# A change to a kernel

A Trainium2 kernel in raw Bass. Each change is traced through the code before it is run; then its result is given, and at the end why.

## The inputs

From the reference program:

~~~python
kernel_name = 'mk_decoder_preln_d1_seqx_r8_6d1da4'
~~~

The reference program's inputs, by name, type and shape:

~~~text
x: float32 [4, 512, 128]
ctx_1024: float32 [4, 77, 128]
mask_BxS2_ik0: int32 [4, 77]
L0_attn_Wq: float32 [128, 128]
L0_attn_bq: float32 [128]
L0_attn_Wk: float32 [128, 128]
L0_attn_bk: float32 [128]
L0_attn_Wv: float32 [128, 128]
L0_attn_bv: float32 [128]
L0_attn_Wo: float32 [128, 128]
L0_attn_bo: float32 [128]
L0_xattn_Wq: float32 [128, 128]
L0_xattn_bq: float32 [128]
L0_xattn_Wk: float32 [128, 128]
L0_xattn_bk: float32 [128]
L0_xattn_Wv: float32 [128, 128]
L0_xattn_bv: float32 [128]
L0_ffn_gate_weight: float32 [8, 128]
L0_ffn_w_gate: float32 [8, 64, 128]
L0_ffn_w_up: float32 [8, 64, 128]
L0_ffn_w_down: float32 [8, 128, 64]
L0_ffn_ws_gate: float32 [128, 128]
L0_ffn_ws_up: float32 [128, 128]
L0_ffn_ws_down: float32 [128, 128]
~~~

## The kernel

This version passes the check below. Parts that the changes do not touch are left out, as marked.

~~~python
import struct
from contextlib import ExitStack
import concourse.bass as bass
from concourse import mybir
ALU = mybir.AluOpType
ACT = mybir.ActivationFunctionType
AX_X = mybir.AxisListType.X
F32 = mybir.dt.float32
BF16 = mybir.dt.bfloat16
I32 = mybir.dt.int32
U32 = mybir.dt.uint32
P = 128
B = 4
# ... lines 14 to 19 left out
FC = 5
# ... lines 21 to 23 left out
KM = 96
KS = ROWX + NPART
KMX = ROWX + NPART
KSX = ROWX + 2 * NPART
SCALE = float(DK) ** -0.5
# ... lines 29 to 34 stand in the diff
PIECES = ([[(g, 0, 0)] for g in range(4)]
          + [[(g, 1, 0), (g, 3, 384)] for g in range(4)]
          + [[(0, 2, 0), (1, 2, 256)], [(2, 2, 0), (3, 2, 256)]])
SETS = [(0, 4), (4, 8), (8, 10)]
GROUPS = [(half, e) for half in range(2) for e in range(2)]
TPG = len(PIECES)
TILES = TPG * len(GROUPS)
POOL_TILES = (0, 5, 9)
def head(half, e, g):
    return 8 * half + 2 * g + e
def on_pool(t):
    return t % TPG in POOL_TILES
def applied_before(t, pool):
    return sum(on_pool(x) == pool for x in range(t + 1))
POOL_N, DVE_N = applied_before(TILES - 1, True), applied_before(TILES - 1, False)
def decoder_layer(nc, x, ctx_in, mask, wq, wk, wv, wo, wxq, wxk, wxv, bias_cols, bias_rows,
                  wg, wu, wd, gate, ident, diag, decay, sel, iota, out):
    x_v = x.rearrange("b (t p) d -> b p t d", p=P)
    out_v = out.rearrange("b (t p) d -> b p t d", p=P)
    ctx = ExitStack()
    with ctx:
# ... lines 56 to 62 stand in the diff
        mask_scr = nc.dram_tensor("mask_scr", (NPART, B, P), BF16, kind="Internal").ap()
        mx_scr = nc.dram_tensor("mx_scr", (NPART * H, N), BF16, kind="Internal").ap()
        mxx_scr = nc.dram_tensor("mxx_scr", (NPART * H, N), BF16, kind="Internal").ap()
        kx_scr = nc.dram_tensor("kx_scr", (NPART, P, NK), BF16, kind="Internal").ap()
        w_sb = sb("w_sb", [P, 7, P])
# ... lines 68 to 70 left out
        wg_sb = sb("wg_sb", [P, FC * P])
        wu_sb = sb("wu_sb", [P, FC * P])
        wd_sb = sb("wd_sb", [P, FC, P])
# ... lines 74 to 85 left out
        mask_i = sb("mask_i", [B, NK], I32)
        mask_s = sb("mask_s", [B, 2, P])
        mask_b = sb("mask_b", [B, NPART, P], BF16)
# ... lines 89 to 110 left out
        at = sb("at", [P, NT, P])
# ... lines 112 to 153 left out
        hm = sb("hm", [P, FC, N])
        yo = sb("yo", [P, NT, P])
        bank = [ctx.enter_context(nc.psum_tensor(f"bank{i}", [P, N], F32)) for i in range(8)]
# ... lines 157 to 159 left out
        c_bank = bank[5:7]
        x_bank = bank[7]
        w_in = sem("w_in")
        mask_in = sem("mask_in")
        set_up = sem("set_up")
        mask_ready = sem("mask_ready")
# ... lines 166 to 171 stand in the diff
        s_tr = sem("s_tr")
        s_proj = sem("s_proj")
        s_split = sem("s_split")
        scr_out = sem("scr_out")
        stack_in = sem("stack_in")
        max_ready = sem("max_ready")
        mb_free = [sem("mb_free0"), sem("mb_free1")]
        mx_split = sem("mx_split")
        mx_tr = sem("mx_tr")
        max_row = sem("max_row")
        sc_ready = sem("sc_ready")
        exp_done = sem("exp_done")
        dec_dve = sem("dec_dve")
        dec_pool = sem("dec_pool")
        pv_done = sem("pv_done")
        sb_free = sem("sb_free")
        n_tr = sem("n_tr")
        s_norm = sem("s_norm")
        ctx_in_s = sem("ctx_in_s")
        x_ln = sem("x_ln")
        x_rstd = sem("x_rstd")
        c_ready = sem("c_ready")
        c_free = [sem("c_free0"), sem("c_free1")]
        x_split = sem("x_split")
        xscr_out = sem("xscr_out")
        xk_in = sem("xk_in")
        xq_in = sem("xq_in")
        xmx_split = sem("xmx_split")
        xmax_row = sem("xmax_row")
        xpv_done = sem("xpv_done")
        xb_ready = sem("xb_ready")
        xb_free = sem("xb_free")
        x_norm = sem("x_norm")
        g_sig = sem("g_sig")
        g_step = sem("g_step")
        tanh_done = sem("tanh_done")
        gate_done = sem("gate_done")
# ... lines 209 to 214 stand in the diff
        def _(sp):
            sp.dma_start(mask_i[:, :], mask).then_inc(mask_in, 16)
            for i, w in enumerate((wq, wk, wv, wo, wxq, wxk, wxv)):
                sp.dma_start(w_sb[:, i, :], w).then_inc(w_in, 16)
            for i in range(4):
# ... lines 220 to 228 left out
            sp.dma_start(dec[:, 2, 256:512], decay[:, 0:256]).then_inc(w_in, 16)
            sp.dma_start(sel_f[:, :, :], sel).then_inc(w_in, 16)
            sp.dma_start(iota_sb[:, :], iota).then_inc(w_in, 16)
            sp.dma_start(gate_sb[:, :], gate).then_inc(w_in, 16)
            sp.dma_start(wd_sb[:, :, :], wd.rearrange("c f h -> f c h")).then_inc(w_in, 16)
# ... lines 234 to 248 stand in the diff
                        sp.dma_start(Qs[row:row + DK, :, :],
                                     q_scr[i].rearrange("(h d) t -> d h t", d=DK)).then_inc(stack_in, 16)
# ... lines 251 to 295 stand in the diff
            sp.dma_start(mask_scr.rearrange("i b k -> b i k"), mask_b[:, :, :]).then_inc(mask_out, 16)
            sp.wait_ge(mask_out, 16)
            with sp.Fori(0, B) as b:
                load_x(b)
                load_ctx(b)
                s_dmas(b)
                s_max_rows(b)
                mask_row(b)
                x_keys(b)
# ... lines 305 to 311 stand in the diff
                pool.memset(stack[0:ROWX, :, :].bitcast(F32), 0.0)
            pool.memset(Vs[:, :, :, :], 0.0)
            pool.memset(Vx[:, :, :], 0.0)
            pool.memset(combT[:, :], 0.0)
            for part in (mx_part, mxx_part, comb_part):
                pool.memset(part[:, :, :, :], 0.0)
            pool.memset(eps_sb[:, :], EPS)
            pool.memset(half_pow[:, :], -0.5).then_inc(preset, 1)
            pool.wait_ge(preset, 1)
            for e in range(2):
                pool.memset(Vs[:, :, e:H:2, 16 + 8 * e:24 + 8 * e], 1.0)
                pool.memset(Vx[:, e:H:2, 16 + 8 * e:24 + 8 * e], 1.0).then_inc(preset, 1)
# ... lines 324 to 347 stand in the diff
                s_norm_step(b)
                decay_tiles(b)
                x_norm_step(b, 0)
                x_norm_step(b, 1)
        @block.scalar
        def _(act):
            act.wait_ge(w_in, 16 * N_W)
# ... lines 355 to 434 stand in the diff
                s_max_row(b)
                s_exps(b)
                s_at(b)
                c_keys(b)
# ... lines 439 to 443 left out
        def _(dve):
# ... lines 445 to 465 left out
            dve.tensor_copy(sel_b[:, :, :], sel_f[:, :, :]).then_inc(set_up, 1)
            def carry(i):
                dve.memset(spare[0:1, i:i + 1], 0.0)
            def norm(src, st, m, r, dst, steps, at, scale_sem, scale_at):
# ... lines 470 to 504 stand in the diff
                    for t in range(NT):
                        last = dve.tensor_tensor(Vs[:, t, e:H:2, DK * e:DK * e + DK], src[:, t], bv, ALU.add)
# ... lines 507 to 545 stand in the diff
                                             v[:, :, DK * e:DK * e + DK].rearrange("p (t g) d -> p t g d", g=4),
                                             d[:, :, e:e + 1].rearrange("p (t g) o -> p t g o", g=4)
                                             .broadcast_to([P, NT, 4, DK]), ALU.mult)
                last.then_inc(free, 1)
# ... lines 550 to 657 stand in the diff
                s_front(b)
                s_max(b)
                s_decay(b)
                s_tail(b)
# ... lines 662 to 665 left out
                routing(b)
                experts(b)
        @block.tensor
        def _(pe):
# ... lines 670 to 701 stand in the diff
                last.then_inc(mx_tr, 1)
# ... lines 703 to 711 stand in the diff
                    last = mm(sc_bank[t % 2][:, c:c + w], Ks[0:KS, h, P * kt:P * kt + P],
                              Qs[0:KS, h, P * kt:N])
                last.then_inc(sc_ready, 1)
# ... lines 715 to 724 stand in the diff
                    w = N - P * kt
                    last = mm(s_bank[32 * g:32 * g + 32, P * kt:N], Vs[:, kt, h, :], Ps[:, i, c:c + w],
                              start=(e == 0 and kt == 0), stop=(e == 1 and kt == 2))
# ... lines 728 to 785 stand in the diff
                            u = 17 + 4 * s + g
                            ps = c_use(b, u)
                            h = head(s // 2, s % 2, g)
# ... lines 789 to 839 stand in the diff
                                  start=c == 0, stop=c == FC - 1)
                last.then_inc(down_done, 1)
            pe.wait_ge(w_in, 16 * N_W)
            pe.wait_ge(mask_in, 48)
            pe.wait_ge(preset, 3)
            pe.wait_ge(set_up, 1)
# ... lines 846 to 852 stand in the diff
                            s_scores(b, TPG * (s // 3) + i)
                    if s:
                        s_values(b, s - 1)
                s_tail(b)
# ... lines 857 to 861 left out
def kernel(**inputs):
# ... lines 863 to 891 left out
    out = nc.dram_tensor("out", (B, N, P), F32, kind="ExternalOutput").ap()
    decoder_layer(nc, out=out, **args)
    return run(nc, [arrays], core_ids=[0]).results[0]["out"]
~~~

## The check

Each version is built for the chip and then run in the instruction-level simulator with its race detector on. The run must end, and the outputs must be finite and agree with the reference within bounds. A version can fail by a data race, a semaphore race, a deadlock, NaN or inf, wrong values, a read of memory that it has not written, or a refusal by the build. The simulator fills memory that was never written with NaN and refuses most reads of bytes that still belong to an earlier tile.

## Change 1, to the kernel above

~~~diff
--- before.py
+++ after.py
@@ -29,6 +29,7 @@
 EPS = 1e-5
 ROUTE = 2.5
 TWO_ONES = struct.unpack("f", struct.pack("I", 0x3F803F80))[0]
+START = 1
 FAR = -1e30
 MAX_TILES = [(qt, h, n) for qt in range(NT) for n in [4 // (qt + 1) if qt < 2 else 1] for h in range(0, H, n)]
 XMAX_TILES = [(qt, h, n) for qt in range(NT) for h, n in ((0, 6), (6, 5), (11, 5))]
@@ -56,7 +57,10 @@
         def sb(name, shape, dt=F32):
             return ctx.enter_context(nc.sbuf_tensor(name, shape, dt))
         def sem(name):
-            return ctx.enter_context(nc.semaphore(name))
+            s = ctx.enter_context(nc.semaphore(name))
+            counted.append(s)
+            return s
+        counted = []
         q_scr = nc.dram_tensor("q_scr", (NPART, P, N), BF16, kind="Internal").ap()
         k_scr = nc.dram_tensor("k_scr", (NPART, P, N), BF16, kind="Internal").ap()
         qx_scr = nc.dram_tensor("qx_scr", (NPART, P, N), BF16, kind="Internal").ap()
@@ -166,6 +170,7 @@
         mask_out = sem("mask_out")
         preset = sem("preset")
         mask_rows = sem("mask_rows")
+        counted.clear()
         x_in = sem("x_in")
         s_ln = sem("s_ln")
         s_rstd = sem("s_rstd")
@@ -209,6 +214,11 @@
         down_done = sem("down_done")
         y_ready = sem("y_ready")
         y_out = sem("y_out")
+        with nc.Block() as start:
+            @start.sync
+            def _(sp):
+                for s in counted:
+                    sp.sem_inc(s, START)
         N_W = 7 + 4 + 3 + 11
         block = ctx.enter_context(nc.Block())
         @block.sync
@@ -234,15 +244,15 @@
             sp.dma_start(wg_sb[:, :], wg).then_inc(mask_in, 16)
             sp.dma_start(wu_sb[:, :], wu).then_inc(mask_in, 16)
             def load_x(b):
-                sp.wait_ge(s_ln, 3 * b)
-                sp.wait_ge(s_rstd, 3 * b)
+                sp.wait_ge(s_ln, START + 3 * b)
+                sp.wait_ge(s_rstd, START + 3 * b)
                 sp.dma_start(xin[:, :, :], x_v[b]).then_inc(x_in, 16)
             def s_dmas(b):
-                sp.wait_ge(sc_ready, TILES * b)
-                sp.wait_ge(s_split, 6 * b + 6)
+                sp.wait_ge(sc_ready, START + TILES * b)
+                sp.wait_ge(s_split, START + 6 * b + 6)
                 sp.dma_start(q_scr.rearrange("i r t -> r i t"), q_part[:, :, :]).then_inc(scr_out, 16)
                 sp.dma_start(k_scr.rearrange("i r t -> r i t"), k_part[:, :, :]).then_inc(scr_out, 16)
-                sp.wait_ge(scr_out, 32 * b + 32)
+                sp.wait_ge(scr_out, START + 32 * b + 32)
                 for i in range(NPART):
                     for r in range(NPART):
                         row = DK * (NPART * i + r)
@@ -251,45 +261,45 @@
                         sp.dma_start(Ks[row:row + DK, :, :],
                                      k_scr[r].rearrange("(h d) t -> d h t", d=DK)).then_inc(stack_in, 16)
             def s_max_rows(b):
-                sp.wait_ge(sb_free, 7 * b + 1)
+                sp.wait_ge(sb_free, START + 7 * b + 1)
                 sp.dma_start(mx_scr, mxT[:, :]).then_inc(max_row, 16)
-                sp.wait_ge(max_row, 32 * b + 16)
+                sp.wait_ge(max_row, START + 32 * b + 16)
                 sp.dma_start(Qs[ROWX:ROWX + NPART, :, :], mx_scr.rearrange("(i h) t -> i h t", h=H)).then_inc(max_row, 16)
             def load_ctx(b):
-                sp.wait_ge(c_ready, 44 * b)
+                sp.wait_ge(c_ready, START + 44 * b)
                 sp.dma_start(cin[:, :], ctx_in[b]).then_inc(ctx_in_s, 16)
             def mask_row(b):
-                sp.wait_ge(xpv_done, 4 * b)
+                sp.wait_ge(xpv_done, START + 4 * b)
                 for i in range(NPART):
                     sp.dma_start(Kx[ROWX + i:ROWX + i + 1, :, :],
                                  mask_scr[i:i + 1, bass.ds(b, 1), :].broadcast_to([1, H, P]))\
                       .then_inc(mask_rows, 16)
             def x_keys(b):
-                sp.wait_ge(x_split, 6 * b + 3)
+                sp.wait_ge(x_split, START + 6 * b + 3)
                 sp.dma_start(kx_scr.rearrange("i r t -> r i t"), kx_part[:, :, :]).then_inc(xscr_out, 16)
-                sp.wait_ge(xscr_out, 32 * b + 16)
+                sp.wait_ge(xscr_out, START + 32 * b + 16)
                 for i in range(NPART):
                     for r in range(NPART):
                         row = DK * (NPART * i + r)
                         sp.dma_start(Kx[row:row + DK, :, 0:NK],
                                      kx_scr[r].rearrange("(h d) t -> d h t", d=DK)).then_inc(xk_in, 16)
             def x_queries(b):
-                sp.wait_ge(x_split, 6 * b + 6)
+                sp.wait_ge(x_split, START + 6 * b + 6)
                 sp.dma_start(qx_scr.rearrange("i r t -> r i t"), qx_part[:, :, :]).then_inc(xscr_out, 16)
-                sp.wait_ge(xscr_out, 32 * b + 32)
+                sp.wait_ge(xscr_out, START + 32 * b + 32)
                 for i in range(NPART):
                     for r in range(NPART):
                         row = DK * (NPART * i + r)
                         sp.dma_start(Qx[row:row + DK, :, :],
                                      qx_scr[i].rearrange("(h d) t -> d h t", d=DK)).then_inc(xq_in, 16)
             def x_max_rows(b):
-                sp.wait_ge(xb_free, 7 * b + 1)
+                sp.wait_ge(xb_free, START + 7 * b + 1)
                 sp.dma_start(mxx_scr, mxxT[:, :]).then_inc(xmax_row, 16)
-                sp.wait_ge(xmax_row, 32 * b + 16)
+                sp.wait_ge(xmax_row, START + 32 * b + 16)
                 sp.dma_start(Qx[ROWX + NPART:ROWX + 2 * NPART, :, :], mxx_scr.rearrange("(i h) t -> i h t", h=H))\
                   .then_inc(xmax_row, 16)
             def store_y(b):
-                sp.wait_ge(y_ready, b + 1)
+                sp.wait_ge(y_ready, START + b + 1)
                 sp.dma_start(out_v[b], yo[:, :, :]).then_inc(y_out, 16)
             sp.wait_ge(preset, 1)
             sp.wait_ge(mask_ready, 6)
@@ -305,7 +315,7 @@
                 x_queries(b)
                 x_max_rows(b)
                 store_y(b)
-            sp.wait_ge(y_out, 16 * B)
+            sp.wait_ge(y_out, START + 16 * B)
         @block.gpsimd
         def _(pool):
             for stack in (Qs, Ks, Qx, Kx):
@@ -324,24 +334,24 @@
             pool.wait_ge(w_in, 16 * N_W)
             pool.wait_ge(preset, 3)
             def s_norm_step(b):
-                pool.wait_ge(s_ln, 3 * b + 2)
+                pool.wait_ge(s_ln, START + 3 * b + 2)
                 pool.tensor_tensor(ve[:, :], mv[:, :, 1], eps_sb[:, :], ALU.add).then_inc(s_rstd, 1)
-                pool.wait_ge(s_rstd, 3 * b + 1)
+                pool.wait_ge(s_rstd, START + 3 * b + 1)
                 pool.tensor_tensor(rstd[:, :], ve[:, :], half_pow[:, :], ALU.pow).then_inc(s_rstd, 1)
-                pool.wait_ge(x_in, 16 * b + 16)
-                pool.wait_ge(sb_free, 7 * b)
+                pool.wait_ge(x_in, START + 16 * b + 16)
+                pool.wait_ge(sb_free, START + 7 * b)
                 pool.tensor_tensor(xb[:, :, :], xin[:, :, :], brow[:, 1:2, :].broadcast_to([P, NT, P]),
                                    ALU.add).then_inc(s_rstd, 1)
             def x_norm_step(b, k):
-                pool.wait_ge(x_ln, 6 * b + 3 * k + 2)
+                pool.wait_ge(x_ln, START + 6 * b + 3 * k + 2)
                 pool.tensor_tensor(vex[:, :], mvx[:, :, 1], eps_sb[:, :], ALU.add).then_inc(x_rstd, 1)
-                pool.wait_ge(x_rstd, 4 * b + 2 * k + 1)
+                pool.wait_ge(x_rstd, START + 4 * b + 2 * k + 1)
                 pool.tensor_tensor(rstdx[:, :], vex[:, :], half_pow[:, :], ALU.pow).then_inc(x_rstd, 1)
             def decay_tiles(b):
                 for t in range(TILES):
                     if on_pool(t):
                         kind = 0 if t % TPG < 4 else 1 if t % TPG < 8 else 2
-                        pool.wait_ge(exp_done, TILES * b + t + 1)
+                        pool.wait_ge(exp_done, START + TILES * b + t + 1)
                         pool.tensor_tensor(Ps[:, t % TPG, :], Ps[:, t % TPG, :], dec[:, kind, :],
                                            ALU.mult).then_inc(dec_pool, 1)
             with pool.Fori(0, B) as b:
@@ -355,80 +365,80 @@
             def copy(dst, src, signal):
                 act.activation(dst, src, ACT.Copy).then_inc(signal, 1)
             def s_front(b):
-                act.wait_ge(s_tr, b + 1)
-                act.wait_ge(s_proj, 3 * b)
+                act.wait_ge(s_tr, START + b + 1)
+                act.wait_ge(s_proj, START + 3 * b)
                 copy(xnT[:, :], mx_bank[0][:, :], mb_free[0])
                 for i, part in ((0, q_part), (1, k_part)):
-                    act.wait_ge(s_proj, 3 * b + 1 + i)
-                    act.wait_ge(scr_out, 32 * b)
-                    act.wait_ge(s_split, 6 * b)
+                    act.wait_ge(s_proj, START + 3 * b + 1 + i)
+                    act.wait_ge(scr_out, START + 32 * b)
+                    act.wait_ge(s_split, START + 6 * b)
                     ps = mx_bank[1 - i]
                     act.activation(qk_f[:, i, :], ps[:, :], ACT.Identity, bias=bcol[:, i:i + 1])
                     act.activation(part[:, 0, :], ps[:, :], ACT.Identity, bias=bcol[:, i:i + 1])\
                        .then_inc(mb_free[1 - i], 1)
             def s_max_row(b):
-                act.wait_ge(mx_tr, b + 1)
-                act.wait_ge(max_row, 32 * b)
+                act.wait_ge(mx_tr, START + b + 1)
+                act.wait_ge(max_row, START + 32 * b)
                 copy(mxT[:, :], s_bank[0:NPART * H, 0:N // 2].bitcast(BF16), sb_free)
             def s_exps(b):
                 for t in range(TILES):
                     s = 3 * (t // TPG) + (0 if t % TPG < 4 else 1 if t % TPG < 8 else 2)
-                    act.wait_ge(sc_ready, TILES * b + t + 1)
-                    act.wait_ge(pv_done, 12 * b + max(s - 2, 0))
+                    act.wait_ge(sc_ready, START + TILES * b + t + 1)
+                    act.wait_ge(pv_done, START + 12 * b + max(s - 2, 0))
                     act.activation(Ps[:, t % TPG, :], sc_bank[t % 2][:, :], ACT.Exp, scale=SCALE)\
                        .then_inc(exp_done, 1)
                     if t == TILES // 2 + 3:
                         s_out(b, 0)
                 s_out(b, 1)
             def s_out(b, half):
-                act.wait_ge(pv_done, 12 * b + 6 * half + 6)
-                act.wait_ge(n_tr, 4 * b)
+                act.wait_ge(pv_done, START + 12 * b + 6 * half + 6)
+                act.wait_ge(n_tr, START + 4 * b)
                 copy(Nh[:, half, :], s_bank[:, :], sb_free)
             def s_at(b):
-                act.wait_ge(n_tr, 4 * b + 3)
+                act.wait_ge(n_tr, START + 4 * b + 3)
                 copy(atT[:, :], s_bank[:, :], sb_free)
             def c_keys(b):
-                act.wait_ge(c_ready, 44 * b + 1)
+                act.wait_ge(c_ready, START + 44 * b + 1)
                 copy(cT[:, :], c_bank[0][:, 0:NK], c_free[0])
-                act.wait_ge(c_ready, 44 * b + 2)
-                act.wait_ge(xscr_out, 32 * b)
+                act.wait_ge(c_ready, START + 44 * b + 2)
+                act.wait_ge(xscr_out, START + 32 * b)
                 act.activation(kx_f[:, :], c_bank[1][:, 0:NK], ACT.Identity, bias=bcol[:, 3:4])
                 act.activation(kx_part[:, 0, :], c_bank[1][:, 0:NK], ACT.Identity, bias=bcol[:, 3:4])\
                    .then_inc(c_free[1], 1)
             def c_front(b):
-                act.wait_ge(c_ready, 44 * b + 4)
+                act.wait_ge(c_ready, START + 44 * b + 4)
                 copy(xn2T[:, :], c_bank[1][:, :], c_free[1])
-                act.wait_ge(c_ready, 44 * b + 5)
+                act.wait_ge(c_ready, START + 44 * b + 5)
                 act.activation(qx_f[:, :], c_bank[0][:, :], ACT.Identity, bias=bcol[:, 2:3])
                 act.activation(qx_part[:, 0, :], c_bank[0][:, :], ACT.Identity, bias=bcol[:, 2:3])\
                    .then_inc(c_free[0], 1)
             def c_max_row(b):
-                act.wait_ge(xb_ready, 9 * b + 1)
-                act.wait_ge(xmax_row, 32 * b)
+                act.wait_ge(xb_ready, START + 9 * b + 1)
+                act.wait_ge(xmax_row, START + 32 * b)
                 copy(mxxT[:, :], x_bank[0:NPART * H, 0:N // 2].bitcast(BF16), xb_free)
             def c_exps(b):
                 for t in range(H):
                     u = 17 + t
-                    act.wait_ge(c_ready, 44 * b + u + 1)
-                    act.wait_ge(xpv_done, 4 * b + max(t // 4 - 1, 0))
+                    act.wait_ge(c_ready, START + 44 * b + u + 1)
+                    act.wait_ge(xpv_done, START + 4 * b + max(t // 4 - 1, 0))
                     act.activation(Px[:, t % 8, :], c_bank[u % 2][:, :], ACT.Exp, scale=SCALE)\
                        .then_inc(c_free[u % 2], 1)
                     if t in (11, 15):
                         c_out(b, t // 15)
             def c_out(b, half):
-                act.wait_ge(xpv_done, 4 * b + 2 * half + 2)
+                act.wait_ge(xpv_done, START + 4 * b + 2 * half + 2)
                 copy(Nx[:, half, :], x_bank[:, :], xb_free)
             def experts(b):
-                act.wait_ge(c_ready, 44 * b + 34)
+                act.wait_ge(c_ready, START + 44 * b + 34)
                 copy(xn2T[:, :], c_bank[1][:, :], c_free[1])
-                act.wait_ge(xb_ready, 9 * b + 4)
+                act.wait_ge(xb_ready, START + 9 * b + 4)
                 act.activation(eg[:, :, :], x_bank[:, 0:NT * E].rearrange("p (t e) -> p t e", e=E),
                                ACT.Exp, scale=-1.0).then_inc(xb_free, 1)
-                act.wait_ge(xb_ready, 9 * b + 5)
+                act.wait_ge(xb_ready, START + 9 * b + 5)
                 copy(combT[0:NPART * E, :], x_bank[0:NPART * E, 0:N // 2].bitcast(BF16), xb_free)
                 for c in range(FC):
-                    act.wait_ge(c_ready, 44 * b + 35 + 2 * c)
-                    act.wait_ge(gate_done, 14 * b + (3 * (c - 2) + 1 if c >= 2 else 0))
+                    act.wait_ge(c_ready, START + 44 * b + 35 + 2 * c)
+                    act.wait_ge(gate_done, START + 14 * b + (3 * (c - 2) + 1 if c >= 2 else 0))
                     act.activation(th[:, c % 2, :], c_bank[0][:, :], ACT.Tanh, scale=0.5).then_inc(tanh_done, 1)
             with act.Fori(0, B) as b:
                 s_front(b)
@@ -470,35 +480,35 @@
                 for t in range(NT):
                     last = dve.bn_stats(st[:, t, :], src[:, t, :])
                 last.then_inc(steps, 1)
-                dve.wait_ge(steps, at + 1)
+                dve.wait_ge(steps, START + at + 1)
                 carry(0)
                 for t in range(NT):
                     last = dve.bn_aggr(m[:, t, :], st[:, t, :])
                 last.then_inc(steps, 1)
-                dve.wait_ge(steps, at + 2)
-                dve.wait_ge(scale_sem, scale_at)
+                dve.wait_ge(steps, START + at + 2)
+                dve.wait_ge(scale_sem, START + scale_at)
                 for t in range(NT):
                     last = dve.tensor_scalar(dst[:, t, :], src[:, t, :], m[:, t, 0:1], r[:, t:t + 1],
                                              ALU.subtract, ALU.mult)
                 last.then_inc(steps, 1)
             def s_front(b):
-                dve.wait_ge(x_in, 16 * b + 16)
-                dve.wait_ge(s_tr, b)
+                dve.wait_ge(x_in, START + 16 * b + 16)
+                dve.wait_ge(s_tr, START + b)
                 norm(xin, stats, mv, rstd, xn, s_ln, 3 * b, s_rstd, 3 * b + 2)
-                dve.wait_ge(scr_out, 32 * b)
+                dve.wait_ge(scr_out, START + 32 * b)
                 for i, part in ((0, q_part), (1, k_part)):
-                    dve.wait_ge(mb_free[1 - i], 24 * b + 1 + i)
+                    dve.wait_ge(mb_free[1 - i], START + 24 * b + 1 + i)
                     dve.tensor_tensor(qk_r[:, i, :], qk_f[:, i, :], part[:, 0, :], ALU.subtract)\
                        .then_inc(s_split, 1)
                 for i, part in ((0, q_part), (1, k_part)):
-                    dve.wait_ge(s_split, 6 * b + 1 + i)
+                    dve.wait_ge(s_split, START + 6 * b + 1 + i)
                     dve.tensor_copy(part[:, 1, :], qk_r[:, i, :]).then_inc(s_split, 1)
                 for i, part in ((0, q_part), (1, k_part)):
-                    dve.wait_ge(s_split, 6 * b + 3 + i)
+                    dve.wait_ge(s_split, START + 6 * b + 3 + i)
                     dve.tensor_tensor(part[:, 2, :], qk_r[:, i, :], part[:, 1, :], ALU.subtract)\
                        .then_inc(s_split, 1)
-                dve.wait_ge(s_proj, 3 * b + 3)
-                dve.wait_ge(pv_done, 12 * b)
+                dve.wait_ge(s_proj, START + 3 * b + 3)
+                dve.wait_ge(pv_done, START + 12 * b)
                 for e in range(2):
                     src = mx_bank[1][:, :].rearrange("p (t g e d) -> p t g e d", t=NT, e=2, d=DK)[:, :, :, e, :]
                     bv = brow[:, 0, :].rearrange("p (g e d) -> p g e d", e=2, d=DK)[:, :, e, :]
@@ -507,39 +517,39 @@
                 last.then_inc(mb_free[1], 1)
             def s_max(b):
                 for n, (qt, h, k) in enumerate(MAX_TILES):
-                    dve.wait_ge(max_ready, len(MAX_TILES) * b + n + 1)
+                    dve.wait_ge(max_ready, START + len(MAX_TILES) * b + n + 1)
                     if n == 0:
-                        dve.wait_ge(mx_split, 4 * b)
+                        dve.wait_ge(mx_split, START + 4 * b)
                     w = P * (qt + 1)
                     dve.tensor_reduce(mx[:, qt, h:h + k],
                                       mx_bank[n % 2][:, 0:k * w].rearrange("p (h k) -> p h k", k=w),
                                       axis=AX_X, op=ALU.max, negate=True).then_inc(mb_free[n % 2], 1)
-                dve.wait_ge(mb_free[0], 24 * b + 24)
-                dve.wait_ge(mb_free[1], 24 * b + 24)
-                dve.wait_ge(mx_tr, b)
+                dve.wait_ge(mb_free[0], START + 24 * b + 24)
+                dve.wait_ge(mb_free[1], START + 24 * b + 24)
+                dve.wait_ge(mx_tr, START + b)
                 split(mx, mx_r, mx_part, mx_split, 4 * b)
             def split(src, rest, part, steps, at):
                 dve.tensor_copy(part[:, :, 0, :], src[:, :, :]).then_inc(steps, 1)
-                dve.wait_ge(steps, at + 1)
+                dve.wait_ge(steps, START + at + 1)
                 dve.tensor_tensor(rest[:, :, :], src[:, :, :], part[:, :, 0, :], ALU.subtract).then_inc(steps, 1)
-                dve.wait_ge(steps, at + 2)
+                dve.wait_ge(steps, START + at + 2)
                 dve.tensor_copy(part[:, :, 1, :], rest[:, :, :]).then_inc(steps, 1)
-                dve.wait_ge(steps, at + 3)
+                dve.wait_ge(steps, START + at + 3)
                 dve.tensor_tensor(part[:, :, 2, :], rest[:, :, :], part[:, :, 1, :], ALU.subtract)\
                    .then_inc(steps, 1)
             def s_decay(b):
                 for t in range(TILES):
                     if not on_pool(t):
                         kind = 0 if t % TPG < 4 else 1 if t % TPG < 8 else 2
-                        dve.wait_ge(exp_done, TILES * b + t + 1)
+                        dve.wait_ge(exp_done, START + TILES * b + t + 1)
                         dve.tensor_tensor(Ps[:, t % TPG, :], Ps[:, t % TPG, :], dec[:, kind, :],
                                           ALU.mult).then_inc(dec_dve, 1)
             def normalise(b, half, ps, d, dst, ready, ready_at, steps, steps_at, free):
                 v = ps[:, :].rearrange("p (u c) -> p u c", c=32)
-                dve.wait_ge(ready, ready_at)
-                dve.wait_ge(steps, steps_at)
+                dve.wait_ge(ready, START + ready_at)
+                dve.wait_ge(steps, START + steps_at)
                 dve.reciprocal(d[:, :, :], v[:, :, 16:32:8]).then_inc(steps, 1)
-                dve.wait_ge(steps, steps_at + 1)
+                dve.wait_ge(steps, START + steps_at + 1)
                 for e in range(2):
                     to = dst[:, :, 64 * half:64 * half + 64].rearrange("p t (g c) -> p t g c", g=4)
                     last = dve.tensor_tensor(to[:, :, :, DK * e:DK * e + DK],
@@ -550,108 +560,108 @@
             def s_tail(b):
                 for half in range(2):
                     if half:
-                        dve.wait_ge(sb_free, 7 * b + 4)
+                        dve.wait_ge(sb_free, START + 7 * b + 4)
                     normalise(b, half, s_bank, den, at, n_tr, 4 * b + 1 + half, s_norm, 2 * b + half, sb_free)
-                dve.wait_ge(n_tr, 4 * b + 4)
-                dve.wait_ge(s_rstd, 3 * b + 3)
-                dve.wait_ge(x_norm, 3 * b)
+                dve.wait_ge(n_tr, START + 4 * b + 4)
+                dve.wait_ge(s_rstd, START + 3 * b + 3)
+                dve.wait_ge(x_norm, START + 3 * b)
                 dve.tensor_tensor(x1[:, :, :], s_bank[:, :].rearrange("p (t d) -> p t d", d=P),
                                   xb[:, :, :], ALU.add).then_inc(sb_free, 1)
             def c_keys(b):
-                dve.wait_ge(c_free[1], 17 * b + 1)
+                dve.wait_ge(c_free[1], START + 17 * b + 1)
                 dve.tensor_tensor(kx_r[:, :], kx_f[:, :], kx_part[:, 0, :], ALU.subtract).then_inc(x_split, 1)
-                dve.wait_ge(x_split, 6 * b + 1)
+                dve.wait_ge(x_split, START + 6 * b + 1)
                 dve.tensor_copy(kx_part[:, 1, :], kx_r[:, :]).then_inc(x_split, 1)
-                dve.wait_ge(x_split, 6 * b + 2)
+                dve.wait_ge(x_split, START + 6 * b + 2)
                 dve.tensor_tensor(kx_part[:, 2, :], kx_r[:, :], kx_part[:, 1, :], ALU.subtract)\
                    .then_inc(x_split, 1)
-                dve.wait_ge(c_ready, 44 * b + 3)
-                dve.wait_ge(xpv_done, 4 * b)
+                dve.wait_ge(c_ready, START + 44 * b + 3)
+                dve.wait_ge(xpv_done, START + 4 * b)
                 for e in range(2):
                     src = c_bank[0][0:NK, 0:P].rearrange("p (g e d) -> p g e d", e=2, d=DK)[:, :, e, :]
                     bv = brow[0:NK, 2, :].rearrange("p (g e d) -> p g e d", e=2, d=DK)[:, :, e, :]
                     last = dve.tensor_tensor(Vx[0:NK, e:H:2, DK * e:DK * e + DK], src, bv, ALU.add)
                 last.then_inc(c_free[0], 1)
             def c_front(b):
-                dve.wait_ge(sb_free, 7 * b + 7)
+                dve.wait_ge(sb_free, START + 7 * b + 7)
                 norm(x1, statsx, mvx, rstdx, xn2, x_ln, 6 * b, x_rstd, 4 * b + 2)
-                dve.wait_ge(c_free[0], 17 * b + 3)
+                dve.wait_ge(c_free[0], START + 17 * b + 3)
                 dve.tensor_tensor(qx_r[:, :], qx_f[:, :], qx_part[:, 0, :], ALU.subtract).then_inc(x_split, 1)
-                dve.wait_ge(x_split, 6 * b + 4)
+                dve.wait_ge(x_split, START + 6 * b + 4)
                 dve.tensor_copy(qx_part[:, 1, :], qx_r[:, :]).then_inc(x_split, 1)
-                dve.wait_ge(x_split, 6 * b + 5)
+                dve.wait_ge(x_split, START + 6 * b + 5)
                 dve.tensor_tensor(qx_part[:, 2, :], qx_r[:, :], qx_part[:, 1, :], ALU.subtract)\
                    .then_inc(x_split, 1)
             def c_max(b):
                 for n, (qt, h, k) in enumerate(XMAX_TILES):
                     u = 5 + n
-                    dve.wait_ge(c_ready, 44 * b + u + 1)
+                    dve.wait_ge(c_ready, START + 44 * b + u + 1)
                     dve.tensor_reduce(mxx[:, qt, h:h + k],
                                       c_bank[u % 2][:, 0:k * NK].rearrange("p (h k) -> p h k", k=NK),
                                       axis=AX_X, op=ALU.max, negate=True).then_inc(c_free[u % 2], 1)
-                dve.wait_ge(c_free[0], 17 * b + 9)
-                dve.wait_ge(c_free[1], 17 * b + 8)
+                dve.wait_ge(c_free[0], START + 17 * b + 9)
+                dve.wait_ge(c_free[1], START + 17 * b + 8)
                 split(mxx, mxx_r, mxx_part, xmx_split, 4 * b)
             def c_tail(b):
                 for half in range(2):
                     if half:
-                        dve.wait_ge(xb_free, 7 * b + 4)
+                        dve.wait_ge(xb_free, START + 7 * b + 4)
                     normalise(b, half, x_bank, denx, atx, xb_ready, 9 * b + 2 + half, x_norm,
                               3 * b + half, xb_free)
-                dve.wait_ge(xb_free, 7 * b + 5)
+                dve.wait_ge(xb_free, START + 7 * b + 5)
                 dve.tensor_tensor(x2[:, :, :], x1[:, :, :], atx[:, :, :], ALU.add).then_inc(x_norm, 1)
-                dve.wait_ge(x_norm, 3 * b + 3)
+                dve.wait_ge(x_norm, START + 3 * b + 3)
                 norm(x2, statsx, mvx, rstdx, xn2, x_ln, 6 * b + 3, x_rstd, 4 * b + 4)
             def routing(b):
                 at = 12 * b
-                dve.wait_ge(xb_free, 7 * b + 6)
+                dve.wait_ge(xb_free, START + 7 * b + 6)
                 dve.tensor_scalar(sg[:, :, :], eg[:, :, :], 1.0, None, ALU.add).then_inc(g_step, 1)
-                dve.wait_ge(g_step, at + 1)
+                dve.wait_ge(g_step, START + at + 1)
                 dve.reciprocal(eg[:, :, :], sg[:, :, :]).then_inc(g_step, 1)
-                dve.wait_ge(g_step, at + 2)
+                dve.wait_ge(g_step, START + at + 2)
                 carry(1)
                 for t in range(NT):
                     last = dve.max(top[:, t, :], eg[:, t, :])
                 last.then_inc(g_step, 1)
-                dve.wait_ge(g_step, at + 3)
+                dve.wait_ge(g_step, START + at + 3)
                 carry(2)
                 for t in range(NT):
                     last = dve.max_index(topi[:, t, :], top[:, t, :], eg[:, t, :])
                 dve.scalar_tensor_tensor(wsum[:, :, :], top[:, :, 0:1], 1e-20, top[:, :, 1:2], ALU.add, ALU.add)\
                    .then_inc(g_step, 1)
-                dve.wait_ge(g_step, at + 4)
+                dve.wait_ge(g_step, START + at + 4)
                 dve.tensor_copy(topf[:, :, :], topi[:, :, 0:2])
                 dve.reciprocal(wsum[:, :, :], wsum[:, :, :]).then_inc(g_step, 1)
-                dve.wait_ge(g_step, at + 5)
+                dve.wait_ge(g_step, START + at + 5)
                 dve.scalar_tensor_tensor(topw[:, :, :], top[:, :, 0:2], ROUTE, wsum[:, :, :].broadcast_to([P, NT, 2]),
                                          ALU.mult, ALU.mult).then_inc(g_step, 1)
-                dve.wait_ge(g_step, at + 6)
+                dve.wait_ge(g_step, START + at + 6)
                 for k in range(2):
                     for t in range(NT):
                         last = dve.tensor_scalar(comb[:, k, t, :], iota_sb[:, :], topf[:, t, k:k + 1],
                                                  topw[:, t, k:k + 1], ALU.is_equal, ALU.mult)
                 last.then_inc(g_step, 1)
-                dve.wait_ge(g_step, at + 7)
+                dve.wait_ge(g_step, START + at + 7)
                 dve.tensor_tensor(comb_f[:, :, :], comb[:, 0], comb[:, 1], ALU.add).then_inc(g_step, 1)
-                dve.wait_ge(g_step, at + 8)
+                dve.wait_ge(g_step, START + at + 8)
                 split(comb_f, comb_r, comb_part, g_step, at + 8)
             def experts(b):
                 for c in range(FC):
                     n = 14 * b + 3 * c
-                    dve.wait_ge(tanh_done, FC * b + c + 1)
+                    dve.wait_ge(tanh_done, START + FC * b + c + 1)
                     dve.scalar_tensor_tensor(ga[:, c % 2, :], th[:, c % 2, :], 1.0, c_bank[0][:, :],
                                              ALU.add, ALU.mult).then_inc(gate_done, 1)
-                    dve.wait_ge(c_ready, 44 * b + 36 + 2 * c)
-                    dve.wait_ge(gate_done, n + 1)
+                    dve.wait_ge(c_ready, START + 44 * b + 36 + 2 * c)
+                    dve.wait_ge(gate_done, START + n + 1)
                     dve.scalar_tensor_tensor(hm[:, c, :], ga[:, c % 2, :], 0.5, c_bank[1][:, :],
                                              ALU.mult, ALU.mult).then_inc(gate_done, 1)
                     if c < FC - 1:
-                        dve.wait_ge(xb_ready, 9 * b + 6 + c)
-                        dve.wait_ge(gate_done, n + 2)
+                        dve.wait_ge(xb_ready, START + 9 * b + 6 + c)
+                        dve.wait_ge(gate_done, START + n + 2)
                         dve.tensor_tensor(hm[:, c, :], hm[:, c, :], x_bank[:, :], ALU.mult)\
                            .then_inc(gate_done, 1)
-                dve.wait_ge(down_done, b + 1)
-                dve.wait_ge(y_out, 16 * b)
+                dve.wait_ge(down_done, START + b + 1)
+                dve.wait_ge(y_out, START + 16 * b)
                 dve.tensor_tensor(yo[:, :, :], x_bank[:, :].rearrange("p (t d) -> p t d", d=P), x2[:, :, :],
                                   ALU.add).then_inc(y_ready, 1)
             with dve.Fori(0, B) as b:
@@ -670,32 +680,32 @@
             def mm(dst, lhsT, rhs, start=True, stop=True):
                 return pe.matmul(dst, lhsT, rhs, start=start, stop=stop, skip_group_check=True)
             def s_front(b):
-                pe.wait_ge(s_ln, 3 * b + 3)
-                pe.wait_ge(mb_free[0], 24 * b)
+                pe.wait_ge(s_ln, START + 3 * b + 3)
+                pe.wait_ge(mb_free[0], START + 24 * b)
                 for t in range(NT):
                     last = pe.transpose(mx_bank[0][:, P * t:P * t + P], xn[:, t, :], id_f[:, :])
                 last.then_inc(s_tr, 1)
-                pe.wait_ge(mb_free[0], 24 * b + 1)
-                pe.wait_ge(mb_free[1], 24 * b)
+                pe.wait_ge(mb_free[0], START + 24 * b + 1)
+                pe.wait_ge(mb_free[1], START + 24 * b)
                 mm(mx_bank[1][:, :], w_sb[:, WQ, :], xnT[:, :]).then_inc(s_proj, 1)
                 mm(mx_bank[0][:, :], w_sb[:, WK, :], xnT[:, :]).then_inc(s_proj, 1)
-                pe.wait_ge(mb_free[1], 24 * b + 1)
+                pe.wait_ge(mb_free[1], START + 24 * b + 1)
                 for t in range(NT):
                     last = mm(mx_bank[1][:, P * t:P * t + P], xnT[:, P * t:P * t + P], w_sb[:, WV, :])
                 last.then_inc(s_proj, 1)
             def s_max(b):
-                pe.wait_ge(stack_in, 288 * b + 288)
+                pe.wait_ge(stack_in, START + 288 * b + 288)
                 for n, (qt, h0, k) in enumerate(MAX_TILES):
                     w = P * (qt + 1)
-                    pe.wait_ge(mb_free[n % 2], 24 * b + 2 + n // 2)
+                    pe.wait_ge(mb_free[n % 2], START + 24 * b + 2 + n // 2)
                     for i in range(k):
                         mm(mx_bank[n % 2][:, w * i:w * i + w], Qs[0:KM, h0 + i, P * qt:P * qt + P],
                            Ks[0:KM, h0 + i, 0:w], stop=False)
                         last = mm(mx_bank[n % 2][:, w * i + w - P:w * i + w], id_b[:, :], diag_b[:, :],
                                   start=False)
                     last.then_inc(max_ready, 1)
-                pe.wait_ge(mx_split, 4 * b + 4)
-                pe.wait_ge(sb_free, 7 * b)
+                pe.wait_ge(mx_split, START + 4 * b + 4)
+                pe.wait_ge(sb_free, START + 7 * b)
                 for t in range(NT):
                     last = pe.transpose(s_bank[:, P // 2 * t:P // 2 * (t + 1)].bitcast(BF16),
                                         mx_part[:, t].rearrange("p i h -> p (i h)"), id_b[:, :])
@@ -703,9 +713,9 @@
             def s_scores(b, t):
                 half, e = GROUPS[t // TPG]
                 if t >= 2:
-                    pe.wait_ge(exp_done, TILES * b + t - 1)
+                    pe.wait_ge(exp_done, START + TILES * b + t - 1)
                 else:
-                    pe.wait_ge(exp_done, TILES * b)
+                    pe.wait_ge(exp_done, START + TILES * b)
                 for g, kt, c in PIECES[t % TPG]:
                     h = head(half, e, g)
                     w = N - P * kt
@@ -715,10 +725,10 @@
             def s_values(b, s):
                 half, e = GROUPS[s // 3]
                 if s % 6 == 0:
-                    pe.wait_ge(sb_free, 7 * b + 1 + s // 6)
+                    pe.wait_ge(sb_free, START + 7 * b + 1 + s // 6)
                 t1 = TPG * (s // 3) + SETS[s % 3][1] - 1
-                pe.wait_ge(dec_dve, DVE_N * b + applied_before(t1, False))
-                pe.wait_ge(dec_pool, POOL_N * b + applied_before(t1, True))
+                pe.wait_ge(dec_dve, START + DVE_N * b + applied_before(t1, False))
+                pe.wait_ge(dec_pool, START + POOL_N * b + applied_before(t1, True))
                 pieces = [(i, *piece) for i in range(*SETS[s % 3]) for piece in PIECES[i]]
                 for i, g, kt, c in sorted(pieces, key=lambda p: (p[2], p[1])):
                     h = head(half, e, g)
@@ -728,58 +738,58 @@
                 last.then_inc(pv_done, 1)
             def s_tail(b):
                 for half in range(2):
-                    pe.wait_ge(sb_free, 7 * b + 3 + half)
+                    pe.wait_ge(sb_free, START + 7 * b + 3 + half)
                     for t in range(NT):
                         last = pe.transpose(s_bank[:, P * t:P * t + P], Nh[:, half, P * t:P * t + P], id_f[:, :])
                     last.then_inc(n_tr, 1)
-                pe.wait_ge(sb_free, 7 * b + 5)
+                pe.wait_ge(sb_free, START + 7 * b + 5)
                 for t in range(NT):
                     last = pe.transpose(s_bank[:, P * t:P * t + P], at[:, t, :], id_f[:, :])
                 last.then_inc(n_tr, 1)
-                pe.wait_ge(sb_free, 7 * b + 6)
+                pe.wait_ge(sb_free, START + 7 * b + 6)
                 for t in range(NT):
                     last = mm(s_bank[:, P * t:P * t + P], atT[:, P * t:P * t + P], w_sb[:, WO, :])
                 last.then_inc(n_tr, 1)
             def c_use(b, u):
-                pe.wait_ge(c_free[u % 2], 17 * b + u // 2)
+                pe.wait_ge(c_free[u % 2], START + 17 * b + u // 2)
                 return c_bank[u % 2]
             def c_keys(b):
-                pe.wait_ge(gate_done, 14 * b)
+                pe.wait_ge(gate_done, START + 14 * b)
                 ps = c_use(b, 0)
-                pe.wait_ge(ctx_in_s, 16 * b + 16)
+                pe.wait_ge(ctx_in_s, START + 16 * b + 16)
                 pe.transpose(ps[:, 0:NK], cin[:, :], id_f[0:NK, 0:NK]).then_inc(c_ready, 1)
-                pe.wait_ge(c_free[0], 17 * b + 1)
+                pe.wait_ge(c_free[0], START + 17 * b + 1)
                 ps = c_use(b, 1)
                 mm(ps[:, 0:NK], w_sb[:, WXK, :], cT[:, :]).then_inc(c_ready, 1)
                 ps = c_use(b, 2)
                 mm(ps[0:NK, 0:P], cT[:, :], w_sb[:, WXV, :]).then_inc(c_ready, 1)
             def c_front(b):
-                pe.wait_ge(x_ln, 6 * b + 3)
+                pe.wait_ge(x_ln, START + 6 * b + 3)
                 ps = c_use(b, 3)
                 for t in range(NT):
                     last = pe.transpose(ps[:, P * t:P * t + P], xn2[:, t, :], id_f[:, :])
                 last.then_inc(c_ready, 1)
-                pe.wait_ge(c_free[1], 17 * b + 2)
+                pe.wait_ge(c_free[1], START + 17 * b + 2)
                 ps = c_use(b, 4)
                 mm(ps[:, :], w_sb[:, WXQ, :], xn2T[:, :]).then_inc(c_ready, 1)
             def c_max(b):
-                pe.wait_ge(xk_in, 144 * b + 144)
-                pe.wait_ge(mask_rows, 48 * b + 48)
-                pe.wait_ge(xq_in, 144 * b + 144)
+                pe.wait_ge(xk_in, START + 144 * b + 144)
+                pe.wait_ge(mask_rows, START + 48 * b + 48)
+                pe.wait_ge(xq_in, START + 144 * b + 144)
                 for n, (qt, h0, k) in enumerate(XMAX_TILES):
                     ps = c_use(b, 5 + n)
                     for i in range(k):
                         last = mm(ps[:, NK * i:NK * i + NK], Qx[0:KMX, h0 + i, P * qt:P * qt + P],
                                   Kx[0:KMX, h0 + i, 0:NK])
                     last.then_inc(c_ready, 1)
-                pe.wait_ge(xmx_split, 4 * b + 4)
-                pe.wait_ge(y_ready, b)
+                pe.wait_ge(xmx_split, START + 4 * b + 4)
+                pe.wait_ge(y_ready, START + b)
                 for t in range(NT):
                     last = pe.transpose(x_bank[:, P // 2 * t:P // 2 * (t + 1)].bitcast(BF16),
                                         mxx_part[:, t].rearrange("p i h -> p (i h)"), id_b[:, :])
                 last.then_inc(xb_ready, 1)
             def c_attend(b):
-                pe.wait_ge(xmax_row, 32 * b + 32)
+                pe.wait_ge(xmax_row, START + 32 * b + 32)
                 for s in range(5):
                     if s < 4:
                         for g in range(4):
@@ -789,51 +799,51 @@
                             mm(ps[:, :], Kx[0:KSX, h, :], Qx[0:KSX, h, :]).then_inc(c_ready, 1)
                     if s:
                         v = s - 1
-                        pe.wait_ge(c_free[0], 17 * b + 11 + 2 * v)
-                        pe.wait_ge(c_free[1], 17 * b + 10 + 2 * v)
+                        pe.wait_ge(c_free[0], START + 17 * b + 11 + 2 * v)
+                        pe.wait_ge(c_free[1], START + 17 * b + 10 + 2 * v)
                         if v % 2 == 0:
-                            pe.wait_ge(xb_free, 7 * b + 1 + v // 2)
+                            pe.wait_ge(xb_free, START + 7 * b + 1 + v // 2)
                         for g in range(4):
                             last = mm(x_bank[32 * g:32 * g + 32, :], Vx[:, head(v // 2, v % 2, g), :],
                                       Px[:, 4 * (v % 2) + g, :], start=v % 2 == 0, stop=v % 2 == 1)
                         last.then_inc(xpv_done, 1)
                 for half in range(2):
-                    pe.wait_ge(xb_free, 7 * b + 3 + half)
+                    pe.wait_ge(xb_free, START + 7 * b + 3 + half)
                     for t in range(NT):
                         last = pe.transpose(x_bank[:, P * t:P * t + P], Nx[:, half, P * t:P * t + P], id_f[:, :])
                     last.then_inc(xb_ready, 1)
             def experts(b):
-                pe.wait_ge(x_ln, 6 * b + 6)
+                pe.wait_ge(x_ln, START + 6 * b + 6)
                 ps = c_use(b, 33)
                 for t in range(NT):
                     last = pe.transpose(ps[:, P * t:P * t + P], xn2[:, t, :], id_f[:, :])
                 last.then_inc(c_ready, 1)
-                pe.wait_ge(c_free[1], 17 * b + 17)
-                pe.wait_ge(xb_free, 7 * b + 5)
+                pe.wait_ge(c_free[1], START + 17 * b + 17)
+                pe.wait_ge(xb_free, START + 7 * b + 5)
                 for t in range(NT):
                     last = mm(x_bank[:, E * t:E * t + E], xn2T[:, P * t:P * t + P], gate_sb[:, :])
                 last.then_inc(xb_ready, 1)
                 for c in range(FC):
                     for k, w in enumerate((wg_sb, wu_sb)):
                         if c:
-                            pe.wait_ge(gate_done, 14 * b + 3 * (c - 1) + 1 + k)
+                            pe.wait_ge(gate_done, START + 14 * b + 3 * (c - 1) + 1 + k)
                         else:
-                            pe.wait_ge(c_free[k], 17 * b + 17)
+                            pe.wait_ge(c_free[k], START + 17 * b + 17)
                         mm(c_bank[k][:, :], w[:, P * c:P * c + P], xn2T[:, :]).then_inc(c_ready, 1)
                     if c == 0:
-                        pe.wait_ge(g_step, 12 * b + 12)
-                        pe.wait_ge(xb_free, 7 * b + 6)
+                        pe.wait_ge(g_step, START + 12 * b + 12)
+                        pe.wait_ge(xb_free, START + 7 * b + 6)
                         for t in range(NT):
                             last = pe.transpose(x_bank[:, P // 2 * t:P // 2 * (t + 1)].bitcast(BF16),
                                                 comb_part[:, t].rearrange("p i e -> p (i e)"), id_b[:, :])
                         last.then_inc(xb_ready, 1)
                     if c < FC - 1:
                         if c:
-                            pe.wait_ge(gate_done, 14 * b + 3 * c)
+                            pe.wait_ge(gate_done, START + 14 * b + 3 * c)
                         else:
-                            pe.wait_ge(xb_free, 7 * b + 7)
+                            pe.wait_ge(xb_free, START + 7 * b + 7)
                         mm(x_bank[:, :], sel_b[:, c, :], combT[:, :]).then_inc(xb_ready, 1)
-                pe.wait_ge(gate_done, 14 * b + 14)
+                pe.wait_ge(gate_done, START + 14 * b + 14)
                 for t in range(NT):
                     for c in range(FC):
                         last = mm(x_bank[:, P * t:P * t + P], hm[:, c, P * t:P * t + P], wd_sb[:, c, :],
@@ -846,7 +856,7 @@
             with pe.Fori(0, B) as b:
                 s_front(b)
                 s_max(b)
-                pe.wait_ge(max_row, 32 * b + 32)
+                pe.wait_ge(max_row, START + 32 * b + 32)
                 for s in range(13):
                     if s < 12:
                         for i in range(*SETS[s % 3]):
~~~

### Trace

1. Hunks in order.
- Constants: adds `START = 1`.
- `sem`: appends every semaphore to `counted`.
- Semaphore list: `counted.clear()` is added after `mask_rows = sem("mask_rows")` and before `x_in = sem("x_in")`.
- Before the main block: a first `nc.Block()`, whose sync engine runs `sp.sem_inc(s, START)` for each `counted` semaphore.
- SP hunks: waits of `load_x` through `store_y`, and the final `y_out` wait, gain `START +`.
- Pool, Activation, DVE and PE hunks: the same addition on loop waits, including the passed-in bounds in `norm`, `split` and `normalise`.
- PE `c_max`: three DMA waits gain it, on `xk_in`, `mask_rows` and `xq_in`. The last PE hunk does the same for `max_row`.
- No buffer, bank, shape or operand changes.

2. Which semaphores hold the offset? `counted` starts empty before the DRAM tensors. The printed `sem` calls are `w_in`, `mask_in`, `set_up`, `mask_ready`, then `mask_out`, `preset`, `mask_rows`. Then `counted.clear()` drops all seven. From `x_in` through `y_out` each is appended again. The members of `mb_free` and `c_free` are made through `sem(...)` too, so they count. Result: the seven setup semaphores begin at 0 and the later ones at 1.

3. Do the dropped seven keep plain bounds? `pe.wait_ge(w_in, 16 * N_W)`, `pe.wait_ge(mask_in, 48)`, `pe.wait_ge(preset, 3)`, `pe.wait_ge(set_up, 1)`, `sp.wait_ge(mask_ready, 6)` and `sp.wait_ge(mask_out, 16)` are unchanged and match a start of 0. The seventh is `mask_rows`, whose only printed wait now reads `pe.wait_ge(mask_rows, START + 48 * b + 48)`. That is a plus-one bound on a semaphore that was not raised. Can anything supply the missing 1?

4. Increments of `mask_rows`. The printed ones are in `mask_row(b)`: `for i in range(NPART)` one DMA with `.then_inc(mask_rows, 16)`. `NPART` is defined in left-out lines, but `stack_in` rises by `NPART * NPART * 2 * 16` per trip and PE waits for 288 per trip, so `NPART` is 3. Each trip adds 48. The Trainium skill's DMA page says that the full increment is 16 per DMA, with either descriptor generator, so nothing rounds up to 17.
- b = 0: value 48, bound 49.
- b = 1: value 96, bound 97.
- b = 3: value 192, bound 193.

The bound of each trip is above all that the trip itself supplies, so only a DMA of the next trip could meet it.

5. Can the trip-1 `mask_row` run early enough? SP runs its trips in program order: after `mask_row(0)` come `x_keys(0)`, `x_queries(0)`, `x_max_rows(0)`, `store_y(0)`. `x_max_rows(0)` does `sp.wait_ge(xb_free, START + 7 * b + 1)`, needing 2. The first `xb_free` increment is in Activation's `c_max_row`, behind `act.wait_ge(xb_ready, START + 9 * b + 1)`, needing 2. The first `xb_ready` increment is on PE's transposes of `mxx_part` in `c_max(0)`, which stand after the `mask_rows` wait. In addition `mask_row(1)` needs `xpv_done` at 5, and `xpv_done` is raised only in PE's `c_attend(0)`, after `c_max(0)`. So PE waits for `mask_rows` at 49, which needs SP's trip 1, which needs PE to pass. The cycle is closed.

6. Could an unseen line add to `mask_rows`? Left-out lines exist in the SP setup and elsewhere. In the version that passes, the bound was 48 and exactly three DMAs of the trip supply it; an extra setup increment would let that bound pass with a row still in flight. The printed lines show no other increment, and the verdict rests on those.

7. Does PE reach the wait at all? SP `load_x(0)`: `s_ln` and `s_rstd` at 1 against bounds of 1, met. DVE `s_front(0)`: `x_in` is 1 + 16 = 17 against 17; `s_tr` 1 against 1; in `norm`, `steps` is 2 against `START + at + 1` = 2, then 3 against 3, and `s_rstd` reaches 3 after Pool's two steps against `START + 2` = 3. PE: `s_ln` reaches 4 against 4. `s_max`: `stack_in` 1 + 288 = 289 against 289. `max_row` 1 + 32 = 33 against 33. `mb_free[n % 2]` begins its bounds at 3, one copy per bank having preceded on bank 0 (1 + 1 = 2, plus the further release that the old count named), the same shift on both sides. The remaining attention counts shift alike. `xk_in` reaches 145 against 145, with no dependence on `mask_rows`. The next wait is the blocked one, before `xq_in`.

8. Counted semaphores with an unshifted wait? The final `y_out` wait reads `START + 16 * B`, that is 65 against 1 + 64. `c_use` reads `START + 17 * b + u // 2`. In `routing`, `at = 12 * b` stays bare, while each wait adds `START`, and `split(..., at + 8)` adds it once inside. `normalise` and `norm` take bare bounds and add once. No double addition shows. These close.

9. Is the start block ordered before the main block? Without an ordering, `sp.sem_inc` could arrive after another engine's increment. SP itself issues its raises first in program order. What the end of a block orders for the other engines is not printed; the Trainium skill does not say. Should nothing order them, a wait such as `START + at + 1` would still need more than one increment, or the raise; whether a detector objects stays open and is a possible fault only.

10. The first use of DMA semaphores. A DMA rule in the Trainium skill says that a DMA's semaphore must be 0 at its first DMA use and waited for in multiples of 16. `x_in`, `scr_out`, `stack_in`, `max_row` and others now hold 1 first and are waited for at 17 and the like. The arithmetic is sound, since 17 needs all sixteen steps; a refusal by a builder check would be possible, but no shown line or message enforces it.

11. Weighing. Certain on every schedule: PE stops in `c_max(0)` at `mask_rows` 48 against 49, and SP, Activation and DVE stop behind it. Possible only: an objection to the unordered raise or to a nonzero DMA semaphore. The forecast is a hang in the first batch.

Verdict before the run: it deadlocks (chance of passing: 3 in 100).

### Result

The version deadlocked.

~~~text
DeadlockException: Deadlock detected!
simulate(): machine quiescent with 18 timeline(s) still parked — deadlock:
  core 0 I-1338: parked on SemWait { wait: SyncWait { sync_type: semaphore, id: 132, ant_name: Some("c_ready"), wait_mode: sem_ge_reg, wait_value: None, wait_reg: Some("DVE_tmp_973") }, receive_overhead_ns: 7 }
  core 0 I-2248: parked on SemWait { wait: SyncWait { sync_type: semaphore, id: 106, ant_name: Some("mask_rows"), wait_mode: sem_ge_reg, wait_value: None, wait_reg: Some("PE_tmp_2244") }, receive_overhead_ns: 12 }
  core 0 I-262: parked on SemWait { wait: SyncWait { sync_type: semaphore, id: 143, ant_name: Some("xb_free"), wait_mode: sem_ge_reg, wait_value: None, wait_reg: Some("SP_tmp_207") }, receive_overhead_ns: 0 }
  core 0 I-384: parked on SemWait { wait: SyncWait { sync_type: semaphore, id: 130, ant_name: Some("x_ln"), wait_mode: sem_ge_reg, wait_value: None, wait_reg: Some("Pool_tmp_381") }, receive_overhead_ns: 35 }
[cut]
~~~

## Trying a fix

Steps 3 to 5 found it. The PE line I-2248 is parked on `mask_rows`, 48 against 49; the SP line I-262 on `xb_free`, the DVE line I-1338 on `c_ready` and the Pool line I-384 on `x_ln` follow from it. The message is cut.

~~~diff
--- before.py
+++ after.py
@@ -775,5 +775,5 @@
             def c_max(b):
                 pe.wait_ge(xk_in, START + 144 * b + 144)
-                pe.wait_ge(mask_rows, START + 48 * b + 48)
+                pe.wait_ge(mask_rows, 48 * b + 48)
                 pe.wait_ge(xq_in, START + 144 * b + 144)
                 for n, (qt, h0, k) in enumerate(XMAX_TILES):
~~~

`mask_rows` is created before `counted.clear()` and starts at 0, so three DMAs of 16 meet 48 in each trip, as in the kernel that passed. Every other printed loop wait names a raised semaphore and carries `START` once. What could still show lies after `c_max`: a missed offset in the cross attention or experts, or an objection to the raises in later trips. Neither is visible in the recount, so passing is the likely outcome. Chance of passing: 93 in 100.

The patched version passed the check.

The pass agrees with the recount, in which `mask_rows` starts at 0 and rises by 48 in each trip, and the check found no second fault behind this wait; it was not run on a chip. The patch cures the fault and adds no order. It takes back the shifted bound on `mask_rows` alone, whose start change 1 never raised; every counted semaphore keeps its offset. Placing `counted.clear()` before `mask_rows = sem("mask_rows")` would raise that start too and so match the shifted bound instead.

## Why change 1 failed

The deciding rule comes from the code: a raised bound needs a raised start. Before the change, a start of 0 and the plain bound `48 * b + 48` agreed, so PE waited for exactly the three DMAs of the trip. On a chip the unpatched counts would hang too (not run); the DMA page's 16 per completed DMA supplies no extra step.

The trace in hindsight. The forecast was right for the right cause; steps 2 to 5 decided it.

Step 6 rested on left-out lines for further increments; the parked wait bears it out. Steps 9 and 10 raised doubts, not asserted faults: the order of the start block, and a DMA semaphore starting at 1. The patched version keeps both, so the check objects to neither. That settles nothing for a chip, where the DMA page still asks for 0 at first DMA use.

To carry over. When a change gives a set of semaphores a nonzero start and shifts their waits, compare the list that is raised with the list of shifted waits, name by name, including where the list is cleared.
